# Group norm, bi-level routing attention with depthwise convolution, projection and residual

A Trainium2 kernel in raw Bass, and a series of changes to it. Each change is traced through the code, then its result is given.

The kernel walks 56 rows of seven regions (8 images, 7 rows each) in one software pipeline: statistics of x run 14 rows ahead of attention, and the projections to k and v run 7 rows ahead, that to q 8. TensorE projects, transposes and attends into PSUM banks. ScalarE evacuates most of them and computes the exponentials and the middle depthwise tap; VectorE does the moments, maxima, outer depthwise taps and normalisation. GpSimd gathers the chosen keys, fills the halo rows of v and issues the loads of x and the stores of the output, while the sync queue round-trips v through DRAM to select values. Rings such as xn, lepe, k_sel and v_sel hold rows or regions in flight, and explicit counting semaphores order every producer with its consumers and every reuse of a slot.

## The inputs

The reference program's inputs, by name, type and shape:

~~~text
x: float32 [8, 56, 56, 256]
L0_conv_qkv_w: float32 [768, 256]
L0_conv_qkv_b: float32 [768]
L0_conv_lepe_w: float32 [256, 1, 3, 3]
L0_conv_lepe_b: float32 [256]
L0_conv_out_w: float32 [256, 256]
L0_conv_out_b: float32 [256]
~~~

## The kernel

This version passes the check below.

~~~python
from contextlib import ExitStack
import concourse.bass as bass
from concourse import mybir
F32 = mybir.dt.float32
U32 = mybir.dt.uint32
ALU = mybir.AluOpType
ACT = mybir.ActivationFunctionType
AX = mybir.AxisListType
P = 128
NB, H, W, C = 8, 56, 56, 256
HEADS, HD = 8, 32
NWIN, TOPK = 7, 4
RS = H // NWIN
RT = RS * RS
NREG = NWIN * NWIN
ROW = RS * W
TOK = H * W
KC = C // P
HG = P // HD
KEYS = TOPK * RT
CH = KEYS // P
PADW = W + 2
TWO = PADW + W
GROUP = C // 32
EPS = 1e-5
SCALE = C ** -0.5
TAPS = 9
MID_TAP = 4
OUTER_TAPS = [t for t in range(TAPS) if t != MID_TAP]
LAST = NWIN - 1
LAST_TAP = KC * (TAPS - 1) - KC
V_SLOTS = 3
K_SLOTS = 2
RING = NWIN + 1
X_RING = NWIN + 2
LEPE_RING = NWIN + 3
BANDS = 3
EARLY_BANKS = 6
ALL = NB * NREG
ROWS = NB * NWIN
A_LEAD = NWIN
X_LEAD = 2 * NWIN
def rows_in_order():
    return range(-X_LEAD - 1, ROWS + 2)
def chunk_places():
    places = {}
    used = [0] * EARLY_BANKS
    n = 0
    for s in rows_in_order():
        banks = EARLY_BANKS if s < -1 else 2
        for key in [("v", s + A_LEAD, 0), ("out", s - 2, 1), ("v", s + A_LEAD, 1),
                    ("k", s + A_LEAD, 1), ("k", s + A_LEAD, 0), ("out", s - 1, 0), ("vt", s + A_LEAD, 1),
                    ("q", s + A_LEAD + 1, 0), ("vt", s + A_LEAD, 0), ("q", s + A_LEAD + 1, 1)]:
            if 0 <= key[1] < ROWS:
                places[key] = (n % banks, used[n % banks])
                used[n % banks] += 1
                n += 1
    return places, used
def attention_kernel(nc, x, w_qkv, w_out, b_qkv, b_out, w_tap, b_tap, ident_d, group_d, v_dram, out):
    place, chunks_in = chunk_places()
    with ExitStack() as ctx:
        def sb(name, shape, dt=F32):
            return ctx.enter_context(nc.sbuf_tensor(name, shape, dt))
        def sem(name):
            return ctx.enter_context(nc.semaphore(name))
        wqkv = sb("wqkv", [P, KC, 3 * C])
        wout = sb("wout", [P, KC, C])
        bqkv = sb("bqkv", [P, 3 * KC])
        bq_scaled = sb("bq_scaled", [P, KC])
        bout = sb("bout", [P, KC])
        taps = sb("taps", [P, KC, TAPS])
        btap = sb("btap", [P, KC])
        mid_bias = sb("mid_bias", [P, KC])
        ident = sb("ident", [P, P])
        group = sb("group", [P, P])
        xn = sb("xn", [P, KC, X_RING, ROW])
        k_all = sb("k_all", [P, 2, KC, TOK])
        q_all = sb("q_all", [P, RING, KC, NWIN, RT])
        lepe = sb("lepe", [P, KC, LEPE_RING, ROW])
        v_band = sb("v_band", [P, BANDS, KC, RS + 2, PADW])
        v_stage = sb("v_stage", [TWO, 4, C])
        resid = sb("resid", [P, 2, KC, ROW])
        probs = sb("probs", [P, HG, KEYS])
        probs_t = sb("probs_t", [P, 2, 2, 2 * CH * P])
        k_sel = sb("k_sel", [P, K_SLOTS, KC, KEYS])
        v_sel = sb("v_sel", [P, V_SLOTS, CH, C])
        o_norm = sb("o_norm", [P, P])
        recips = sb("recips", [P, HG, HD])
        recips_t = sb("recips_t", [P, P])
        neg_max = sb("neg_max", [P, 2, HG])
        denom = sb("denom", [P, 2, HG])
        rdenom = sb("rdenom", [P, 2, HG])
        stats = sb("stats", [P, KC, NWIN, 6])
        mv = sb("mv", [P, KC, 2])
        mean = sb("mean", [P, KC])
        dev = sb("dev", [P, KC])
        var2 = sb("var2", [P, KC])
        rstd = sb("rstd", [P, KC])
        neg_half = sb("neg_half", [P, KC])
        shift = sb("shift", [P, KC])
        shift_sum = sb("shift_sum", [P, KC])
        x_sum = sb("x_sum", [P, KC, NREG])
        xn_sum = sb("xn_sum", [P, KC, NREG])
        qk_mean = sb("qk_mean", [P, 2 * KC, NREG])
        affinity = qk_mean[0:NREG, 0, :]
        top = sb("top", [NREG, 8])
        top_idx = sb("top_idx", [NREG, 8], U32)
        idx_row = sb("idx_row", [1, 2, TOPK * NREG], U32)
        s_bank = ctx.enter_context(nc.psum_tensor("s_bank", [P, HG, 512], F32))
        pt_bank = ctx.enter_context(nc.psum_tensor("pt_bank", [P, 512], F32))
        o_bank = ctx.enter_context(nc.psum_tensor("o_bank", [P, 512], F32))
        chunk_bank = [ctx.enter_context(nc.psum_tensor(f"chunk_bank{i}", [P, 512], F32)) for i in range(2)]
        early_bank = [chunk_bank[0][:, :], chunk_bank[1][:, :], s_bank[:, 0, :], s_bank[:, 1, :], s_bank[:, 2, :],
                      pt_bank[:, :]]
        ident_in, weights_in, idx_in = map(sem, ("ident_in", "weights_in", "idx_in"))
        x_loaded = [sem(f"x_loaded{i}") for i in range(X_RING)]
        v_stored = sem("v_stored")
        v_sel_in = [sem(f"v_sel_in{i}") for i in range(V_SLOTS)]
        resid_in = [sem(f"resid_in{i}") for i in range(2)]
        out_stored = [sem(f"out_stored{i}") for i in range(2)]
        chunk_full = [sem(f"chunk_full{i}") for i in range(EARLY_BANKS)]
        chunk_free = [sem(f"chunk_free{i}") for i in range(EARLY_BANKS)]
        dve_self = sem("dve_self")
        setup_done, zeros_done, edges_clear = sem("setup_done"), sem("zeros_done"), sem("edges_clear")
        x_read, row_normed = sem("x_read"), sem("row_normed")
        mean_full, var_full, qk_full, qk_taken, aff_full, aff_taken, mean_taken, var_eps = map(
            sem, ("mean_full", "var_full", "qk_full", "qk_taken", "aff_full", "aff_taken", "mean_taken",
                  "var_eps"))
        mean_done, var_done, rstd_ready, scale_ready = map(
            sem, ("mean_done", "var_done", "rstd_ready", "scale_ready"))
        sums_ready, means_evac, top_done = map(sem, ("sums_ready", "means_evac", "top_done"))
        halo_done, lepe_step, lepe_rows = sem("halo_done"), sem("lepe_step"), sem("lepe_rows")
        k_sel_done = sem("k_sel_done")
        scores_done, max_done, exp_done, inv_done, o_normed = map(
            sem, ("scores_done", "max_done", "exp_done", "inv_done", "o_normed"))
        recips_done, recips_turned, recips_evac = map(sem, ("recips_done", "recips_turned", "recips_evac"))
        probs_turned, probs_t_evac, attn_done, o_row_done = map(
            sem, ("probs_turned", "probs_t_evac", "attn_done", "o_row_done"))
        def side(at, n):
            return s_bank[:, HG - 1, KEYS + at:KEYS + at + n]
        def bank_of(kind, n, k):
            return early_bank[place[kind, n, k][0]]
        def wait_bank(eng, kind, n, k):
            i, before = place[kind, n, k]
            if before:
                eng.wait_ge(chunk_free[i], before)
        def wait_full(eng, kind, n, k):
            i, before = place[kind, n, k]
            eng.wait_ge(chunk_full[i], before + 1)
        def wait_taken(eng, kind, n, k):
            i, before = place[kind, n, k]
            eng.wait_ge(chunk_free[i], before + 1)
        def full(kind, n, k):
            return chunk_full[place[kind, n, k][0]]
        def free(kind, n, k):
            return chunk_free[place[kind, n, k][0]]
        def wait_x(eng, n):
            eng.wait_ge(x_loaded[n % X_RING], 16 * (n // X_RING + 1))
        def by_region(flat):
            return flat.rearrange("p (g r c) -> p r g c", g=NWIN, r=RS)
        def by_image(flat):
            return flat.rearrange("p (r g c) -> p r g c", r=RS, g=NWIN)
        def in_image(flat):
            return flat.rearrange("p (r c) -> p r c", c=W)
        def is_row(n):
            return 0 <= n < ROWS
        def is_region(r):
            return 0 <= r < ALL
        N_WEIGHTS = 7
        def chosen(engine, r):
            first = TOPK * (r % NREG)
            return nc.values_load_multi_w_load_instructions(
                idx_row[0:1, (r // NREG) % 2, first:first + TOPK], engines=[engine], min_val=0, max_val=NREG - 1,
                skip_runtime_bounds_check_because="max_index gives one of the 49 regions")[1]
        block = ctx.enter_context(nc.Block())
        @block.sync
        def _(sp):
            def store_values(n):
                b, rr = divmod(n, NWIN)
                for m in range(2):
                    wait_taken(sp, "vt", n, m)
                if b >= 2 and rr == 0:
                    sp.wait_ge(attn_done, NREG * (b - 1))
                for h in range(2):
                    sp.dma_start(v_dram[b % 2, h:RS:2, rr * W:(rr + 1) * W, :].rearrange("q t d -> t q d"),
                                 v_stage[PADW * h:PADW * h + W, :, :]).then_inc(v_stored, 16)
            def select_values(r):
                reg = chosen(mybir.EngineType.SP, r)
                if r >= V_SLOTS:
                    sp.wait_ge(attn_done, r - V_SLOTS + 1)
                kept = v_dram[(r // NREG) % 2]
                for j in range(TOPK):
                    half = RT * (j % 2)
                    sp.dma_start(v_sel[half:half + RT, r % V_SLOTS, j // 2, :],
                                 kept[:, bass.ds(reg[j] * RS, RS), :]).then_inc(v_sel_in[r % V_SLOTS], 16)
            def load_index(b):
                sp.wait_ge(top_done, b + 1)
                if b >= 2:
                    sp.wait_ge(k_sel_done, NREG * (b - 1))
                sp.dma_start(idx_row[:, b % 2, :], top_idx[:, 0:TOPK]).then_inc(idx_in, 16)
            sp.dma_start(ident[:], ident_d).then_inc(ident_in, 16)
            sp.dma_start(group[:], group_d).then_inc(weights_in, 16)
            sp.dma_start(bqkv[:], b_qkv).then_inc(weights_in, 16)
            sp.dma_start(taps[:], w_tap).then_inc(weights_in, 16)
            sp.dma_start(btap[:], b_tap).then_inc(weights_in, 16)
            sp.dma_start(wqkv[:], w_qkv.rearrange("(k p) o -> p k o", p=P)).then_inc(weights_in, 16)
            sp.dma_start(wout[:], w_out.rearrange("(k p) o -> p k o", p=P)).then_inc(weights_in, 16)
            sp.dma_start(bout[:], b_out).then_inc(weights_in, 16)
            for s in rows_in_order():
                rr = s % NWIN
                for rc in range(NWIN):
                    r = s * NWIN + rc
                    if rc == 0 and is_row(s + A_LEAD - 1) and rr:
                        store_values(s + A_LEAD - 1)
                    if rc == 4 and rr == 0 and is_row(s + A_LEAD):
                        load_index((s + A_LEAD) // NWIN)
                    if is_region(r + 2) and (r + 2) % NREG >= 2:
                        select_values(r + 2)
                    if rc == 6 and rr == LAST and is_row(s + A_LEAD):
                        n = s + A_LEAD
                        store_values(n)
                        sp.wait_ge(idx_in, 16 * (n // NWIN + 1))
                        sp.wait_ge(v_stored, 32 * (n + 1))
                        select_values(r + 1)
                        select_values(r + 2)
            for i in range(2):
                sp.wait_ge(out_stored[i], 16 * (ROWS // 2))
        @block.gpsimd
        def _(pool):
            def gather_keys(r):
                b = r // NREG
                if r % NREG == 0:
                    pool.wait_ge(idx_in, 16 * (b + 1))
                    wait_taken(pool, "k", b * NWIN + LAST, 0)
                    wait_taken(pool, "k", b * NWIN + LAST, 1)
                reg = chosen(mybir.EngineType.Pool, r)
                if r >= K_SLOTS:
                    pool.wait_ge(scores_done, r - K_SLOTS + 1)
                for j in range(TOPK):
                    last = pool.tensor_copy(k_sel[:, r % K_SLOTS, :, RT * j:RT * (j + 1)],
                                            k_all[:, b % 2, :, bass.ds(reg[j] * RT, RT)])
                last.then_inc(k_sel_done, 1)
            def halo(n):
                rr = n % NWIN
                wait_taken(pool, "v", n, 0)
                wait_taken(pool, "v", n, 1)
                if n >= BANDS - 1:
                    pool.wait_ge(lepe_rows, n - BANDS + 2)
                here, above, below = n % BANDS, (n - 1) % BANDS, (n + 1) % BANDS
                if rr:
                    last = pool.tensor_copy(v_band[:, above, :, RS + 1, 1:1 + W], v_band[:, here, :, 1, 1:1 + W])
                else:
                    last = pool.memset(v_band[:, above, :, RS + 1, 1:1 + W], 0.0)
                if rr < LAST:
                    last = pool.tensor_copy(v_band[:, below, :, 0, 1:1 + W], v_band[:, here, :, RS, 1:1 + W])
                else:
                    last = pool.memset(v_band[:, below, :, 0, 1:1 + W], 0.0)
                    if n == ROWS - 1:
                        last = pool.memset(v_band[:, here, :, RS + 1, 1:1 + W], 0.0)
                last.then_inc(halo_done, 1)
            def load_x(n):
                if n >= X_RING:
                    for kind in ("v", "k"):
                        for k in range(KC):
                            wait_full(pool, kind, n - X_RING, k)
                pool.dma_start(xn[:, :, n % X_RING, :], x[n]).then_inc(x_loaded[n % X_RING], 16)
            def load_resid(g):
                if g >= 2:
                    pool.wait_ge(out_stored[g % 2], 16 * (g // 2))
                pool.dma_start(resid[:, g % 2, :, :], x[g]).then_inc(resid_in[g % 2], 16)
            def store_row(g):
                wait_taken(pool, "out", g, 0)
                wait_taken(pool, "out", g, 1)
                pool.dma_start(out[g], resid[:, g % 2, :, :]).then_inc(out_stored[g % 2], 16)
            for n in range(X_RING):
                load_x(n)
            pool.memset(neg_half[:], -0.5).then_inc(zeros_done, 1)
            pool.memset(v_band[:, :, :, :, 0:PADW:PADW - 1].rearrange("p b k r c -> p (b k r) c"), 0.0)
            pool.memset(v_band[:, 0, :, 0, 1:1 + W], 0.0).then_inc(edges_clear, 1)
            pool.wait_ge(zeros_done, 1)
            pool.wait_ge(edges_clear, 1)
            for s in rows_in_order():
                if s == -1:
                    pool.wait_ge(weights_in, 16 * N_WEIGHTS)
                for rc in range(NWIN):
                    r = s * NWIN + rc
                    if is_region(r + 2):
                        gather_keys(r + 2)
                    if rc == 3 and s % NWIN == LAST and is_row(s + X_LEAD):
                        pool.wait_ge(var_eps, (s + X_LEAD) // NWIN + 1)
                        pool.tensor_tensor(rstd[:], var2[:], neg_half[:], ALU.pow).then_inc(rstd_ready, 1)
                    if rc == 0 and X_RING <= s + X_LEAD + 1 < ROWS:
                        load_x(s + X_LEAD + 1)
                    if rc == 4 and is_row(s - 2):
                        store_row(s - 2)
                    if rc == 5 and is_row(s):
                        load_resid(s)
                    if rc == 6 and is_row(s + A_LEAD):
                        halo(s + A_LEAD)
        @block.scalar
        def _(act):
            def k_out(n, k):
                if not is_row(n):
                    return
                b, rr = divmod(n, NWIN)
                if b >= 2 and rr == 0:
                    act.wait_ge(k_sel_done, NREG * (b - 1))
                wait_full(act, "k", n, k)
                act.activation(by_region(k_all[:, b % 2, k, rr * ROW:(rr + 1) * ROW]),
                               by_image(bank_of("k", n, k)[:, 0:ROW]), ACT.Identity,
                               bias=bqkv[:, KC + k:KC + k + 1]).then_inc(free("k", n, k), 1)
            def v_out(n, k):
                if not is_row(n):
                    return
                if n >= BANDS and k == 0:
                    act.wait_ge(lepe_rows, n - BANDS + 1)
                wait_full(act, "v", n, k)
                act.activation(v_band[:, n % BANDS, k, 1:1 + RS, 1:1 + W], in_image(bank_of("v", n, k)[:, 0:ROW]),
                               ACT.Identity, bias=bqkv[:, 2 * KC + k:2 * KC + k + 1])
            def mid_tap(n, k):
                if not is_row(n):
                    return
                if n >= LEPE_RING and k == 0:
                    wait_full(act, "out", n - LEPE_RING, 1)
                act.activation(lepe[:, k, n % LEPE_RING, :], bank_of("v", n, k)[:, 0:ROW], ACT.Identity,
                               bias=mid_bias[:, k:k + 1],
                               scale=taps[:, k, MID_TAP:MID_TAP + 1]).then_inc(free("v", n, k), 1)
            def vt_out(n, m):
                if not is_row(n):
                    return
                if n:
                    act.wait_ge(v_stored, 32 * n)
                wait_full(act, "vt", n, m)
                bank = bank_of("vt", n, m)
                act.copy(v_stage[:, 2 * m:2 * m + 2, :].rearrange("p q c -> p (q c)"), bank[0:TWO, :]).then_inc(free("vt", n, m), 1)
            def q_out(n, k):
                if not is_row(n):
                    return
                if n >= RING:
                    act.wait_ge(scores_done, NWIN * (n - RING + 1))
                wait_full(act, "q", n, k)
                act.activation(q_all[:, n % RING, k, :, :].rearrange("p g (r c) -> p r g c", r=RS),
                               by_image(bank_of("q", n, k)[:, 0:ROW]), ACT.Identity,
                               bias=bq_scaled[:, k:k + 1], scale=SCALE).then_inc(free("q", n, k), 1)
            def qk_means_out(b):
                act.wait_ge(qk_full, b + 1)
                for m in range(2 * KC):
                    ins = act.activation(qk_mean[:, m, :], side(NREG * m, NREG),
                                         ACT.Identity, bias=bqkv[:, m:m + 1], scale=1.0 / RT)
                ins.then_inc(qk_taken, 1)
            def exp(r, u):
                act.wait_ge(max_done, 2 * r + u // 2 + 1)
                if u % 2 == 0 and r:
                    act.wait_ge(probs_turned, 2 * (r - 1) + u // 2 + 1)
                if u == 0 and r >= 2:
                    act.wait_ge(inv_done, r - 1)
                act.activation(probs[:, u, :], s_bank[:, u, 0:KEYS], ACT.Exp, bias=neg_max[:, r % 2, u:u + 1],
                               accum_out=denom[:, r % 2, u:u + 1]).then_inc(exp_done, 1)
            def probs_t_out(r, hf):
                act.wait_ge(probs_turned, 2 * r + hf + 1)
                if r >= 2 and hf == 0:
                    act.wait_ge(attn_done, r - 1)
                act.copy(probs_t[:, r % 2, hf, :], pt_bank[:, :]).then_inc(probs_t_evac, 1)
            def recips_out(r):
                act.wait_ge(recips_turned, r + 1)
                act.copy(recips_t[:], o_bank[:, P:2 * P]).then_inc(recips_evac, 1)
            for s in rows_in_order():
                xr, ar = s + X_LEAD, s + A_LEAD
                if ar == -1:
                    act.wait_ge(weights_in, 16 * N_WEIGHTS)
                    act.wait_ge(setup_done, 1)
                for rc in range(NWIN):
                    r = s * NWIN + rc
                    if rc == 2:
                        mid_tap(ar, 0)
                    elif rc == 4:
                        k_out(ar, 0)
                    if is_region(r):
                        probs_t_out(r, 0)
                    if rc == 0:
                        q_out(ar, 1)
                    elif rc == 1:
                        v_out(ar, 0)
                    elif rc == 3:
                        mid_tap(ar, 1)
                    elif rc == 6:
                        vt_out(ar, 0)
                    if is_region(r + 1):
                        exp(r + 1, 0)
                        exp(r + 1, 1)
                    if is_region(r):
                        probs_t_out(r, 1)
                    if is_region(r + 1):
                        exp(r + 1, 2)
                        exp(r + 1, 3)
                    if rc == 1 and s % NWIN == 0 and is_row(ar):
                        qk_means_out(ar // NWIN)
                    if rc == 2:
                        v_out(ar, 1)
                    elif rc == 3:
                        k_out(ar, 1)
                    if is_region(r):
                        recips_out(r)
                    if rc == 4:
                        vt_out(ar, 1)
                    elif rc == 5:
                        q_out(ar + 1, 0)
        @block.vector
        def _(dve):
            own = [0]
            def settle(ins):
                own[0] += 1
                ins.then_inc(dve_self, 1)
                dve.wait_ge(dve_self, own[0])
            def prepare():
                dve.wait_ge(weights_in, 16 * N_WEIGHTS)
                for k in range(KC):
                    dve.scalar_tensor_tensor(mid_bias[:, k:k + 1], bqkv[:, 2 * KC + k:2 * KC + k + 1],
                                             taps[:, k, MID_TAP:MID_TAP + 1], btap[:, k:k + 1], ALU.mult, ALU.add)
                dve.tensor_scalar(bq_scaled[:], bqkv[:, 0:KC], SCALE, None, ALU.mult).then_inc(setup_done, 1)
            tap_count = [0]
            tap_at = {}
            def outer_tap(n, i):
                if not is_row(n):
                    return
                t, k = OUTER_TAPS[i // KC], i % KC
                if i < KC:
                    dve.wait_ge(halo_done, min(n + 2, ROWS))
                else:
                    dve.wait_ge(lepe_step, tap_at[n, k])
                row = in_image(lepe[:, k, n % LEPE_RING, :])
                ins = dve.scalar_tensor_tensor(
                    row, v_band[:, n % BANDS, k, t // 3:t // 3 + RS, t % 3:t % 3 + W], taps[:, k, t:t + 1], row,
                    ALU.mult, ALU.add)
                if i == LAST_TAP:
                    ins.then_inc(lepe_rows, 1)
                else:
                    tap_count[0] += 1
                    tap_at[n, k] = tap_count[0]
                    ins.then_inc(lepe_step, 1)
            def x_moments(n, k):
                if not is_row(n):
                    return
                b, rr = divmod(n, NWIN)
                if b and rr == 0:
                    dve.wait_ge(mean_done, b)
                wait_x(dve, n)
                dve.bn_stats(stats[:, k, rr, :], xn[:, k, n % X_RING, :]).then_inc(x_read, 1)
            def x_sums(n, k):
                if not is_row(n):
                    return
                b, rr = divmod(n, NWIN)
                if b and rr == 0:
                    dve.wait_ge(sums_ready, b)
                wait_x(dve, n)
                dve.tensor_reduce(x_sum[:, k, rr * NWIN:(rr + 1) * NWIN],
                                  xn[:, k, n % X_RING, :].rearrange("p (r g c) -> p g r c", r=RS, g=NWIN), AX.XY,
                                  ALU.add).then_inc(x_read, 1)
            def normalize(n, k):
                if not is_row(n):
                    return
                dve.wait_ge(scale_ready, n // NWIN + 1)
                dve.wait_ge(x_read, 2 * KC * (n + 1))
                row = xn[:, k, n % X_RING, :]
                dve.tensor_scalar(row, row, rstd[:, k:k + 1], shift[:, k:k + 1], ALU.mult, ALU.add
                                  ).then_inc(row_normed, 1)
            def image_stats(b):
                dve.wait_ge(x_read, 2 * KC * NWIN * (b + 1))
                for k in range(KC):
                    last = dve.bn_aggr(mv[:, k, :], stats[:, k, :, :])
                last.then_inc(mean_done, 1)
            def mean_out(b):
                dve.wait_ge(mean_full, b + 1)
                if b:
                    dve.wait_ge(scale_ready, b)
                dve.tensor_copy(mean[:], side(0, KC)).then_inc(mean_taken, 1)
            def image_var(b):
                dve.wait_ge(mean_taken, b + 1)
                settle(dve.tensor_tensor(dev[:], mv[:, :, 0], mean[:], ALU.subtract))
                settle(dve.tensor_tensor(dev[:], dev[:], dev[:], ALU.mult))
                dve.tensor_tensor(var2[:], dev[:], mv[:, :, 1], ALU.add).then_inc(var_done, 1)
            def image_eps(b):
                dve.wait_ge(var_full, b + 1)
                dve.tensor_scalar(var2[:], side(KC, KC), EPS, None, ALU.add).then_inc(var_eps, 1)
            def image_scale(b):
                dve.wait_ge(rstd_ready, b + 1)
                settle(dve.scalar_tensor_tensor(shift[:], mean[:], -1.0, rstd[:], ALU.mult, ALU.mult))
                dve.tensor_scalar(shift_sum[:], shift[:], float(RT), None, ALU.mult).then_inc(scale_ready, 1)
            def image_sums(b):
                dve.wait_ge(scale_ready, b + 1)
                for k in range(KC):
                    ins = dve.tensor_scalar(xn_sum[:, k, :], x_sum[:, k, :], rstd[:, k:k + 1],
                                            shift_sum[:, k:k + 1], ALU.mult, ALU.add)
                ins.then_inc(sums_ready, 1)
            def affinity_out(b):
                dve.wait_ge(aff_full, b + 1)
                dve.tensor_copy(affinity, side(2 * KC * NREG, NREG)[0:NREG, :]).then_inc(aff_taken, 1)
            def choose(b):
                dve.wait_ge(aff_taken, b + 1)
                if b:
                    dve.wait_ge(idx_in, 16 * b)
                settle(dve.max(top[:], affinity))
                dve.max_index(top_idx[:], top[:], affinity).then_inc(top_done, 1)
            def out_half(g, m):
                if not is_row(g):
                    return
                if m == 0:
                    dve.wait_ge(resid_in[g % 2], 16 * (g // 2 + 1))
                wait_full(dve, "out", g, m)
                res = resid[:, g % 2, m, :]
                dve.scalar_tensor_tensor(res, bank_of("out", g, m)[:, 0:ROW], bout[:, m:m + 1], res, ALU.add,
                                         ALU.add).then_inc(free("out", g, m), 1)
            def maximum(r, hf):
                dve.wait_ge(scores_done, r + 1)
                dve.tensor_reduce(neg_max[:, r % 2, 2 * hf:2 * hf + 2], s_bank[:, 2 * hf:2 * hf + 2, 0:KEYS],
                                  AX.X, ALU.max, negate=True).then_inc(max_done, 1)
            def invert(r):
                dve.wait_ge(exp_done, HG * (r + 1))
                dve.reciprocal(rdenom[:, r % 2, :], denom[:, r % 2, :]).then_inc(inv_done, 1)
            def spread(r):
                dve.wait_ge(inv_done, r + 1)
                if r:
                    dve.wait_ge(recips_turned, r)
                dve.tensor_copy(recips[:], rdenom[:, r % 2, :].unsqueeze(2).to_broadcast([P, HG, HD])
                                ).then_inc(recips_done, 1)
            def normalize_o(r):
                if r:
                    dve.wait_ge(o_row_done, r)
                dve.wait_ge(attn_done, r + 1)
                dve.tensor_tensor(o_norm[:], o_bank[:, 0:P], recips_t[:], ALU.mult).then_inc(o_normed, 1)
            def take_region(r):
                g, rc = divmod(r, NWIN)
                dve.wait_ge(o_normed, r + 1)
                if rc == 0:
                    dve.wait_ge(lepe_rows, g + 1)
                cols = slice(RS * rc, RS * (rc + 1))
                cells = lepe[:, :, g % LEPE_RING, :].rearrange("p k (r c) -> p k r c", c=W)[:, :, :, cols]
                dve.tensor_tensor(cells, o_norm[:].rearrange("p (k r c) -> p k r c", k=KC, r=RS), cells,
                                  ALU.add).then_inc(o_row_done, 1)
            for s in rows_in_order():
                xr, ar = s + X_LEAD, s + A_LEAD
                now, soon = ar - 2, ar - 1
                ends_x = s % NWIN == LAST and is_row(xr)
                begins_a = s % NWIN == 0 and is_row(ar)
                if ar == -1:
                    prepare()
                for rc in range(NWIN):
                    r = s * NWIN + rc
                    if rc == 0 and -A_LEAD <= s < -1:
                        normalize(ar + 1, 1)
                        normalize(ar + 1, 0)
                    if rc == 0:
                        outer_tap(now, 2)
                    elif rc == 3:
                        outer_tap(now, 9)
                    elif rc == 4:
                        outer_tap(now, 12)
                    if is_region(r - 2):
                        take_region(r - 2)
                    if rc == 0:
                        outer_tap(now, 3)
                        outer_tap(now, 5)
                    elif rc == 1:
                        outer_tap(now, 4)
                        x_moments(xr, 1)
                    elif rc == 3:
                        outer_tap(now, 8)
                    elif rc == 4:
                        outer_tap(now, 15)
                    elif rc == 5:
                        out_half(s - 1, 0)
                    if is_region(r):
                        invert(r)
                    if rc == 2:
                        out_half(s - 2, 1)
                    elif rc == 3:
                        outer_tap(now, 10)
                    if is_region(r):
                        spread(r)
                    if is_region(r + 1):
                        maximum(r + 1, 0)
                    if rc == 2 and begins_a:
                        affinity_out(ar // NWIN)
                    elif rc == 2 and ends_x:
                        mean_out(xr // NWIN)
                    elif rc == 3 and ends_x:
                        image_eps(xr // NWIN)
                    if is_region(r + 1):
                        maximum(r + 1, 1)
                    if rc == 0:
                        x_sums(xr, 1)
                    elif rc == 1:
                        x_sums(xr, 0)
                    elif rc == 2 and ends_x:
                        image_var(xr // NWIN)
                    elif rc == 4:
                        if ends_x:
                            image_scale(xr // NWIN)
                        if not -A_LEAD <= s < -1:
                            normalize(ar + 1, 1)
                    if is_region(r - 1):
                        normalize_o(r - 1)
                    if rc == 1:
                        outer_tap(now, 7)
                        x_moments(xr, 0)
                        if ends_x:
                            image_stats(xr // NWIN)
                    elif rc == 2:
                        outer_tap(now, 6)
                        if begins_a:
                            choose(ar // NWIN)
                    elif rc == 3:
                        outer_tap(now, 11)
                        outer_tap(now, 13)
                    elif rc == 4:
                        if not -A_LEAD <= s < -1:
                            normalize(ar + 1, 0)
                        outer_tap(now, 14)
                    elif rc == 5:
                        outer_tap(soon, 1)
                        outer_tap(soon, 0)
                        if ends_x:
                            image_sums(xr // NWIN)
        @block.tensor
        def _(pe):
            pe.wait_ge(ident_in, 16)
            def project(kind, n, k, part):
                if not is_row(n):
                    return
                col = C * ("q", "k", "v").index(kind) + P * k
                if part == 0:
                    pe.wait_ge(row_normed, KC * (n + 1))
                    wait_bank(pe, kind, n, k)
                ins = pe.matmul(bank_of(kind, n, k)[:, 0:ROW], wqkv[:, part, col:col + P],
                                xn[:, part, n % X_RING, :], start=(part == 0), stop=(part == KC - 1))
                if part == KC - 1:
                    ins.then_inc(full(kind, n, k), 1)
            def project_out(g, m, part):
                if not is_row(g):
                    return
                if part == 0:
                    pe.wait_ge(o_row_done, NWIN * (g + 1))
                    wait_bank(pe, "out", g, m)
                ins = pe.matmul(bank_of("out", g, m)[:, 0:ROW], wout[:, part, P * m:P * (m + 1)],
                                lepe[:, part, g % LEPE_RING, :], start=(part == 0), stop=(part == KC - 1))
                if part == KC - 1:
                    ins.then_inc(full("out", g, m), 1)
            def turn_v(n, m):
                if not is_row(n):
                    return
                wait_taken(pe, "v", n, 0)
                wait_taken(pe, "v", n, 1)
                wait_bank(pe, "vt", n, m)
                for q in range(2):
                    at = (1 + 2 * (2 * m + q)) * PADW + 1
                    for k in range(KC):
                        two_rows = v_band[:, n % BANDS, k, :, :].rearrange("p r c -> p (r c)")[:, at:at + TWO]
                        last = pe.transpose(bank_of("vt", n, m)[0:TWO, C * q + P * k:C * q + P * (k + 1)],
                                            two_rows, ident[:])
                last.then_inc(full("vt", n, m), 1)
            def group_means(b):
                if b == 0:
                    pe.wait_ge(weights_in, 16 * N_WEIGHTS)
                pe.wait_ge(mean_done, b + 1)
                pe.matmul(side(0, KC), group[:], mv[:, :, 0], start=True, stop=True).then_inc(mean_full, 1)
            def group_vars(b):
                pe.wait_ge(var_done, b + 1)
                pe.matmul(side(KC, KC), group[:], var2[:], start=True, stop=True).then_inc(var_full, 1)
            def region_means(b):
                pe.wait_ge(sums_ready, b + 1)
                for m in range(2 * KC):
                    for k in range(KC):
                        last = pe.matmul(side(NREG * m, NREG),
                                         wqkv[:, k, P * m:P * (m + 1)], xn_sum[:, k, :],
                                         start=(k == 0), stop=(k == KC - 1))
                last.then_inc(qk_full, 1)
            def affinities(b):
                pe.wait_ge(qk_taken, b + 1)
                for k in range(KC):
                    last = pe.matmul(side(2 * KC * NREG, NREG)[0:NREG, :], qk_mean[:, k, :], qk_mean[:, KC + k, :],
                                     start=(k == 0), stop=(k == KC - 1))
                last.then_inc(aff_full, 1)
            def scores(r):
                g, rc = divmod(r, NWIN)
                pe.wait_ge(k_sel_done, r + 1)
                if rc == 0:
                    wait_taken(pe, "q", g, 0)
                    wait_taken(pe, "q", g, 1)
                if r == 0:
                    for i in (2, 3, 4):
                        pe.wait_ge(chunk_free[i], chunks_in[i])
                for u in range(HG):
                    s = slice(HD * u, HD * (u + 1))
                    for k in range(KC):
                        last = pe.matmul(s_bank[RT * k:RT * (k + 1), u, 0:KEYS], q_all[s, g % RING, k, rc, :],
                                         k_sel[s, r % K_SLOTS, k, :], start=True, stop=True)
                last.then_inc(scores_done, 1)
            def turn_probs(r, hf):
                if r or hf:
                    pe.wait_ge(probs_t_evac, 2 * r + hf)
                else:
                    pe.wait_ge(chunk_free[5], chunks_in[5])
                pe.wait_ge(exp_done, HG * r + 2 * hf + 2)
                for u in (2 * hf, 2 * hf + 1):
                    for c in range(CH):
                        at = P * (CH * (u % 2) + c)
                        t = pe.transpose(pt_bank[:, at:at + P], probs[:, u, P * c:P * (c + 1)], ident[:])
                t.then_inc(probs_turned, 1)
            def attend(r):
                pe.wait_ge(v_sel_in[r % V_SLOTS], 16 * TOPK * (r // V_SLOTS + 1))
                pe.wait_ge(recips_evac, r + 1)
                if r:
                    pe.wait_ge(o_normed, r)
                pe.wait_ge(probs_t_evac, 2 * r + 2)
                for k in range(KC):
                    for c in range(CH):
                        for u in range(HG):
                            head = HG * k + u
                            at = P * (CH * (u % 2) + c) + RT * k
                            last = pe.matmul(o_bank[HD * u:HD * (u + 1), RT * k:RT * (k + 1)],
                                             v_sel[:, r % V_SLOTS, c, HD * head:HD * (head + 1)],
                                             probs_t[:, r % 2, u // 2, at:at + RT],
                                             start=(c == 0), stop=(c == CH - 1))
                last.then_inc(attn_done, 1)
            def turn_recips(r):
                pe.wait_ge(recips_done, r + 1)
                if r:
                    pe.wait_ge(o_normed, r)
                pe.transpose(o_bank[:, P:2 * P], recips[:].rearrange("p u d -> p (u d)"),
                             ident[:]).then_inc(recips_turned, 1)
            for s in rows_in_order():
                xr, ar = s + X_LEAD, s + A_LEAD
                first, last_row = s % NWIN == 0, s % NWIN == LAST
                for rc in range(NWIN):
                    r = s * NWIN + rc
                    if rc == 3:
                        project("k", ar, 1, 0)
                    elif rc == 4:
                        project("k", ar, 0, 1)
                    elif rc == 6:
                        project("q", ar + 1, 0, 1)
                    if is_region(r):
                        turn_probs(r, 0)
                        pe.wait_ge(exp_done, HG * (r + 1))
                    if rc == 1 and first and is_row(ar):
                        region_means(ar // NWIN)
                    elif rc == 2 and first and is_row(ar):
                        affinities(ar // NWIN)
                    elif rc == 3 and first and is_row(ar):
                        pe.wait_ge(aff_taken, ar // NWIN + 1)
                    elif rc == 2 and last_row and is_row(xr):
                        group_means(xr // NWIN)
                    elif rc == 3 and last_row and is_row(xr):
                        group_vars(xr // NWIN)
                    elif rc == 4 and last_row and is_row(xr):
                        pe.wait_ge(var_eps, xr // NWIN + 1)
                    if is_region(r + 1):
                        scores(r + 1)
                    if is_region(r - 1):
                        attend(r - 1)
                    if rc == 2:
                        project("v", ar, 1, 0)
                    elif rc == 4:
                        project_out(s - 1, 0, 0)
                    if is_region(r):
                        turn_probs(r, 1)
                    if rc == 0:
                        project("v", ar, 0, 0)
                        project("v", ar, 0, 1)
                    elif rc == 1:
                        project_out(s - 2, 1, 0)
                        project_out(s - 2, 1, 1)
                    elif rc == 2:
                        project("v", ar, 1, 1)
                    elif rc == 3:
                        project("k", ar, 0, 0)
                    elif rc == 4:
                        project_out(s - 1, 0, 1)
                        turn_v(ar, 1)
                    elif rc == 5:
                        project("q", ar + 1, 0, 0)
                    else:
                        project("q", ar + 1, 1, 0)
                        project("q", ar + 1, 1, 1)
                    if is_region(r):
                        turn_recips(r)
                    if rc == 3:
                        project("k", ar, 1, 1)
                    elif rc == 5:
                        turn_v(ar, 0)
def kernel(x, L0_conv_qkv_w, L0_conv_qkv_b, L0_conv_lepe_w, L0_conv_lepe_b, L0_conv_out_w, L0_conv_out_b):
    import numpy as np
    import concourse.bacc as bacc
    from concourse.bass_utils import run_bass_kernel_spmd as run
    def chunked(a):
        a = np.asarray(a)
        return np.ascontiguousarray(np.moveaxis(a.reshape(-1, P, *a.shape[1:]), 0, 1))
    arrays = {
        "x": np.ascontiguousarray(np.asarray(x).reshape(ROWS, ROW, KC, P).transpose(0, 3, 2, 1)),
        "w_qkv": np.ascontiguousarray(np.asarray(L0_conv_qkv_w).T),
        "w_out": np.ascontiguousarray(np.asarray(L0_conv_out_w).T),
        "b_qkv": chunked(L0_conv_qkv_b),
        "b_out": chunked(L0_conv_out_b),
        "w_tap": chunked(np.asarray(L0_conv_lepe_w).reshape(C, TAPS)),
        "b_tap": chunked(L0_conv_lepe_b),
        "ident": np.eye(P, dtype=np.float32),
        "group": np.kron(np.eye(P // GROUP), np.full((GROUP, GROUP), 1.0 / GROUP)).astype(np.float32),
    }
    nc = bacc.Bacc("TRN2", target_bir_lowering=False, num_devices=1)
    args = [nc.dram_tensor(f"{n}_dram", list(a.shape), F32, kind="ExternalInput").ap() for n, a in arrays.items()]
    v_dram = nc.dram_tensor("v_dram", [2, RS, NREG * RS, C], F32, kind="Internal").ap()
    out = nc.dram_tensor("out_dram", [ROWS, P, KC, ROW], F32, kind="ExternalOutput").ap()
    attention_kernel(nc, *args, v_dram, out)
    r = run(nc, [{f"{n}_dram": a for n, a in arrays.items()}], core_ids=[0])
    return np.ascontiguousarray(r.results[0]["out_dram"].transpose(0, 3, 2, 1)).reshape(NB, H, W, C)
~~~

## The check

Each version is built for the chip and then run in the instruction-level simulator with its race detector on. The run must end, and the outputs must be finite and agree with the reference within bounds. A version can fail by a data race (a PSUM bank conflict among them), a semaphore race, a deadlock, NaN or inf, wrong values, a read of memory that it has not written, or a refusal by the build. The simulator fills memory that was never written with NaN and refuses most reads of bytes that still belong to an earlier tile.

## Change 1, to the kernel above

~~~diff
--- before.py
+++ after.py
@@ -32,7 +32,6 @@
 V_SLOTS = 3
 K_SLOTS = 2
 RING = NWIN + 1
-X_RING = NWIN + 2
 LEPE_RING = NWIN + 3
 BANDS = 3
 EARLY_BANKS = 6
@@ -73,7 +72,7 @@
         mid_bias = sb("mid_bias", [P, KC])
         ident = sb("ident", [P, P])
         group = sb("group", [P, P])
-        xn = sb("xn", [P, KC, X_RING, ROW])
+        xn = sb("xn", [P, KC, RING, ROW])
         k_all = sb("k_all", [P, 2, KC, TOK])
         q_all = sb("q_all", [P, RING, KC, NWIN, RT])
         lepe = sb("lepe", [P, KC, LEPE_RING, ROW])
@@ -113,7 +112,7 @@
         early_bank = [chunk_bank[0][:, :], chunk_bank[1][:, :], s_bank[:, 0, :], s_bank[:, 1, :], s_bank[:, 2, :],
                       pt_bank[:, :]]
         ident_in, weights_in, idx_in = map(sem, ("ident_in", "weights_in", "idx_in"))
-        x_loaded = [sem(f"x_loaded{i}") for i in range(X_RING)]
+        x_loaded = [sem(f"x_loaded{i}") for i in range(RING)]
         v_stored = sem("v_stored")
         v_sel_in = [sem(f"v_sel_in{i}") for i in range(V_SLOTS)]
         resid_in = [sem(f"resid_in{i}") for i in range(2)]
@@ -155,7 +154,7 @@
         def free(kind, n, k):
             return chunk_free[place[kind, n, k][0]]
         def wait_x(eng, n):
-            eng.wait_ge(x_loaded[n % X_RING], 16 * (n // X_RING + 1))
+            eng.wait_ge(x_loaded[n % RING], 16 * (n // RING + 1))
         def by_region(flat):
             return flat.rearrange("p (g r c) -> p r g c", g=NWIN, r=RS)
         def by_image(flat):
@@ -259,11 +258,10 @@
                         last = pool.memset(v_band[:, here, :, RS + 1, 1:1 + W], 0.0)
                 last.then_inc(halo_done, 1)
             def load_x(n):
-                if n >= X_RING:
-                    for kind in ("v", "k"):
-                        for k in range(KC):
-                            wait_full(pool, kind, n - X_RING, k)
-                pool.dma_start(xn[:, :, n % X_RING, :], x[n]).then_inc(x_loaded[n % X_RING], 16)
+                if n >= RING:
+                    wait_full(pool, "q", n - RING, 0)
+                    wait_full(pool, "q", n - RING, 1)
+                pool.dma_start(xn[:, :, n % RING, :], x[n]).then_inc(x_loaded[n % RING], 16)
             def load_resid(g):
                 if g >= 2:
                     pool.wait_ge(out_stored[g % 2], 16 * (g // 2))
@@ -272,7 +270,7 @@
                 wait_taken(pool, "out", g, 0)
                 wait_taken(pool, "out", g, 1)
                 pool.dma_start(out[g], resid[:, g % 2, :, :]).then_inc(out_stored[g % 2], 16)
-            for n in range(X_RING):
+            for n in range(RING):
                 load_x(n)
             pool.memset(neg_half[:], -0.5).then_inc(zeros_done, 1)
             pool.memset(v_band[:, :, :, :, 0:PADW:PADW - 1].rearrange("p b k r c -> p (b k r) c"), 0.0)
@@ -289,7 +287,7 @@
                     if rc == 3 and s % NWIN == LAST and is_row(s + X_LEAD):
                         pool.wait_ge(var_eps, (s + X_LEAD) // NWIN + 1)
                         pool.tensor_tensor(rstd[:], var2[:], neg_half[:], ALU.pow).then_inc(rstd_ready, 1)
-                    if rc == 0 and X_RING <= s + X_LEAD + 1 < ROWS:
+                    if rc == 0 and RING <= s + X_LEAD + 1 < ROWS:
                         load_x(s + X_LEAD + 1)
                     if rc == 4 and is_row(s - 2):
                         store_row(s - 2)
@@ -445,7 +443,7 @@
                 if b and rr == 0:
                     dve.wait_ge(mean_done, b)
                 wait_x(dve, n)
-                dve.bn_stats(stats[:, k, rr, :], xn[:, k, n % X_RING, :]).then_inc(x_read, 1)
+                dve.bn_stats(stats[:, k, rr, :], xn[:, k, n % RING, :]).then_inc(x_read, 1)
             def x_sums(n, k):
                 if not is_row(n):
                     return
@@ -454,14 +452,14 @@
                     dve.wait_ge(sums_ready, b)
                 wait_x(dve, n)
                 dve.tensor_reduce(x_sum[:, k, rr * NWIN:(rr + 1) * NWIN],
-                                  xn[:, k, n % X_RING, :].rearrange("p (r g c) -> p g r c", r=RS, g=NWIN), AX.XY,
+                                  xn[:, k, n % RING, :].rearrange("p (r g c) -> p g r c", r=RS, g=NWIN), AX.XY,
                                   ALU.add).then_inc(x_read, 1)
             def normalize(n, k):
                 if not is_row(n):
                     return
                 dve.wait_ge(scale_ready, n // NWIN + 1)
                 dve.wait_ge(x_read, 2 * KC * (n + 1))
-                row = xn[:, k, n % X_RING, :]
+                row = xn[:, k, n % RING, :]
                 dve.tensor_scalar(row, row, rstd[:, k:k + 1], shift[:, k:k + 1], ALU.mult, ALU.add
                                   ).then_inc(row_normed, 1)
             def image_stats(b):
@@ -632,7 +630,7 @@
                     pe.wait_ge(row_normed, KC * (n + 1))
                     wait_bank(pe, kind, n, k)
                 ins = pe.matmul(bank_of(kind, n, k)[:, 0:ROW], wqkv[:, part, col:col + P],
-                                xn[:, part, n % X_RING, :], start=(part == 0), stop=(part == KC - 1))
+                                xn[:, part, n % RING, :], start=(part == 0), stop=(part == KC - 1))
                 if part == KC - 1:
                     ins.then_inc(full(kind, n, k), 1)
             def project_out(g, m, part):
~~~

The xn ring goes from nine slots to RING, eight, with its x_loaded semaphores, and load_x now waits for the two q chunks of row n - RING instead of the v and k chunks of row n - X_RING. Two things are to be checked: whether load_x's wait covers every matmul that reads the xn slot it overwrites, and whether each row's x_loaded count matches wait_x at eight slots.

load_x(8) is issued at s = -7, rc 0, and overwrites slot 8 % 8 = 0, which holds row 0. It waits with `wait_full(pool, "q", n - RING, 0)` and the same line for chunk 1. The tensor queue projects q for row ar + 1, so row 0's q chunks come at s = -8, rc 5 and 6. Row 0's v and k chunks read the same `xn[:, part, n % RING, :]` one turn later, at s = -7: v at rc 0 and 2, k at rc 3 and 4. Matmuls complete in program order, as the Trainium skill's TensorE page states, so the q increments cover what precedes them and nothing behind. The first matmuls behind them are the two parts of project("v", 0, 0), and no wait holds the DMA until they finish.

Rows 0 to 7 are loaded before the loop and rows 8 to 55 inside it, seven per slot, which matches `16 * (n // RING + 1)`. The counts hold, but x[8] is written into an xn slot with row 0's v matmuls still unordered against it: a data race.

Verdict: it fails with a data race.

Result: the version failed with a data race.

~~~text
RaceCondition: Single-core race (core 0)
WRITE(xn) without proper synchronization with prior op READ(xn) which is PE instruction #8, but this WRITE is only synchronized with PE instructions through #6. The current op is SDMA packets on SWDGE queue 0 (qPoolDynamic) engines 0,1,2,3,4,5,6,7,8,9,10,11,12,13,14,15 (#8 on engine 0).
Prior Instruction I-51100 :  PE Matmult out=[dt.float32@s_bank_set:[[2048, 128], [1, 448]]] in=[dt.float32@xn_set+3584:[[7168, 128], [1, 448]], dt.float32@wqkv_set+1280:[[1536, 128], [1, 128]]] start_tensor_calc=False stop_tensor_calc=True tile_size=(128, 128) tile_position=(0, 0)  update:S[chunk_full2]++1
[cut]
~~~

## Change 2, to the kernel above

~~~diff
--- before.py
+++ after.py
@@ -84,7 +84,7 @@
         probs_t = sb("probs_t", [P, 2, 2, 2 * CH * P])
         k_sel = sb("k_sel", [P, K_SLOTS, KC, KEYS])
         v_sel = sb("v_sel", [P, V_SLOTS, CH, C])
-        o_norm = sb("o_norm", [P, P])
+        o_norm = sb("o_norm", [P, 2, P])
         recips = sb("recips", [P, HG, HD])
         recips_t = sb("recips_t", [P, P])
         neg_max = sb("neg_max", [P, 2, HG])
@@ -240,6 +240,15 @@
                     last = pool.tensor_copy(k_sel[:, r % K_SLOTS, :, RT * j:RT * (j + 1)],
                                             k_all[:, b % 2, :, bass.ds(reg[j] * RT, RT)])
                 last.then_inc(k_sel_done, 1)
+            def take_region(r):
+                g, rc = divmod(r, NWIN)
+                pool.wait_ge(o_normed, r + 1)
+                if rc == 0:
+                    pool.wait_ge(lepe_rows, g + 1)
+                cols = slice(RS * rc, RS * (rc + 1))
+                cells = lepe[:, :, g % LEPE_RING, :].rearrange("p k (r c) -> p k r c", c=W)[:, :, :, cols]
+                pool.tensor_tensor(cells, o_norm[:, r % 2, :].rearrange("p (k r c) -> p k r c", k=KC, r=RS), cells,
+                                   ALU.add).then_inc(o_row_done, 1)
             def halo(n):
                 rr = n % NWIN
                 wait_taken(pool, "v", n, 0)
@@ -286,6 +295,8 @@
                     r = s * NWIN + rc
                     if is_region(r + 2):
                         gather_keys(r + 2)
+                    if is_region(r - 2):
+                        take_region(r - 2)
                     if rc == 3 and s % NWIN == LAST and is_row(s + X_LEAD):
                         pool.wait_ge(var_eps, (s + X_LEAD) // NWIN + 1)
                         pool.tensor_tensor(rstd[:], var2[:], neg_half[:], ALU.pow).then_inc(rstd_ready, 1)
@@ -524,19 +535,10 @@
                 dve.tensor_copy(recips[:], rdenom[:, r % 2, :].unsqueeze(2).to_broadcast([P, HG, HD])
                                 ).then_inc(recips_done, 1)
             def normalize_o(r):
-                if r:
-                    dve.wait_ge(o_row_done, r)
+                if r >= 2:
+                    dve.wait_ge(o_row_done, r - 1)
                 dve.wait_ge(attn_done, r + 1)
-                dve.tensor_tensor(o_norm[:], o_bank[:, 0:P], recips_t[:], ALU.mult).then_inc(o_normed, 1)
-            def take_region(r):
-                g, rc = divmod(r, NWIN)
-                dve.wait_ge(o_normed, r + 1)
-                if rc == 0:
-                    dve.wait_ge(lepe_rows, g + 1)
-                cols = slice(RS * rc, RS * (rc + 1))
-                cells = lepe[:, :, g % LEPE_RING, :].rearrange("p k (r c) -> p k r c", c=W)[:, :, :, cols]
-                dve.tensor_tensor(cells, o_norm[:].rearrange("p (k r c) -> p k r c", k=KC, r=RS), cells,
-                                  ALU.add).then_inc(o_row_done, 1)
+                dve.tensor_tensor(o_norm[:, r % 2, :], o_bank[:, 0:P], recips_t[:], ALU.mult).then_inc(o_normed, 1)
             for s in rows_in_order():
                 xr, ar = s + X_LEAD, s + A_LEAD
                 now, soon = ar - 2, ar - 1
@@ -555,8 +557,6 @@
                         outer_tap(now, 9)
                     elif rc == 4:
                         outer_tap(now, 12)
-                    if is_region(r - 2):
-                        take_region(r - 2)
                     if rc == 0:
                         outer_tap(now, 3)
                         outer_tap(now, 5)
~~~

take_region moves from the vector engine to gpsimd, o_norm gets two slots indexed by r % 2, and normalize_o waits for one region fewer on o_row_done. Two things are to be checked: whether normalize_o's wait for o_row_done at r - 1 ensures that its o_norm slot has been read, and whether take_region's place in the gpsimd queue leaves no cycle of waits with gather_keys, store_row and halo.

Region r uses slot r % 2, so normalize_o(r) overwrites what region r - 2 left. take_region adds one to `o_row_done` per region, in order, so r - 1 means regions 0 to r - 2 are finished. The Trainium skill's GPSIMD page has an instruction complete only when reads and writes are done on all eight cores, so the slot has been read.

At iteration r gpsimd queues gather_keys(r + 2), then take_region(r - 2). The first needs scores(r), in the tensor queue's iteration r - 1, fed by gather_keys(r) two iterations back. The second needs normalize_o(r - 2), in the vector's iteration r - 1, which asks for take_region(r - 4), queued at r - 2. store_row(s - 2), at rc 4, needs out_half(s - 2, 1), at the vector's rc 2; its project_out needs 7(s - 1) regions, all queued by iteration 7s - 6.

The vector's rc 5, region q, waits in `outer_tap(soon, 1)` for halo(s + 7), queued at rc 6 behind take_region(q - 1). That needs normalize_o(q - 1), which precedes the tap within rc 5. halo's own `lepe_rows` count ends at rc 4, so no circle closes.

Verdict: it passes the check.

Result: the version passed the check.

## Change 3, to the kernel above

~~~diff
--- before.py
+++ after.py
@@ -272,7 +272,7 @@
                 wait_taken(pool, "out", g, 0)
                 wait_taken(pool, "out", g, 1)
                 pool.dma_start(out[g], resid[:, g % 2, :, :]).then_inc(out_stored[g % 2], 16)
-            for n in range(X_RING):
+            for n in range(RING):
                 load_x(n)
             pool.memset(neg_half[:], -0.5).then_inc(zeros_done, 1)
             pool.memset(v_band[:, :, :, :, 0:PADW:PADW - 1].rearrange("p b k r c -> p (b k r) c"), 0.0)
@@ -289,7 +289,7 @@
                     if rc == 3 and s % NWIN == LAST and is_row(s + X_LEAD):
                         pool.wait_ge(var_eps, (s + X_LEAD) // NWIN + 1)
                         pool.tensor_tensor(rstd[:], var2[:], neg_half[:], ALU.pow).then_inc(rstd_ready, 1)
-                    if rc == 0 and X_RING <= s + X_LEAD + 1 < ROWS:
+                    if rc == 0 and RING <= s + X_LEAD + 1 < ROWS:
                         load_x(s + X_LEAD + 1)
                     if rc == 4 and is_row(s - 2):
                         store_row(s - 2)
~~~

The loads of x issued before the gpsimd loop cover RING rows instead of X_RING, and the loop's own loads start at row RING, while xn keeps X_RING slots. Two things are to be checked: whether gpsimd reaches load_x of row 8 without waiting on vector work that itself needs that row, and whether every row is loaded exactly once so that the x_loaded counts match wait_x.

Row 8 is now loaded by `load_x(s + X_LEAD + 1)` at s = -7, rc 0. Ahead of it gpsimd has eight loads, three memsets with waits on its own semaphores, and at s = -8, rc 3, the wait for `var_eps` at 1 with the pow behind it. image_eps(0) supplies that count at the vector's s = -8, rc 3. It rests on image_stats(0), which needs `x_read` at 28: four reads of each of rows 0 to 6, all loaded before the loop. The vector first asks for row 8 in x_sums at s = -6, rc 0. For n = 8 the test `if n >= X_RING` is false, so the load has no wait of its own and fills the unused slot 8. No circle exists.

The first loop covers rows 0 to 7. The guard `RING <= s + X_LEAD + 1 < ROWS` admits s = -7 to 40, hence rows 8 to 55. All 56 rows are loaded once, in order. Row n raises x_loaded[n % 9] by 16, and wait_x asks for `16 * (n // X_RING + 1)`, exactly that slot's loads through row n. Every reuse still waits for the v and k chunks of row n - 9.

Verdict: it passes the check.

Result: the version passed the check.
